# A change to a kernel

A Trainium2 kernel in raw Bass. Each change is traced through the code before it is run; then its result is given, and at the end why.

## The inputs

From the reference program:

~~~python
kernel_name = 'mk_flamingo_gated_d4_seqx_r8_5fb62d'
~~~

The reference program's inputs, by name, type and shape:

~~~text
x: float32 [4, 256, 256]
itok_BxS_13_99985: int32 [4, 256]
ctx_2048: float32 [4, 256, 256]
mask_Bx1xSxS_fk0: float32 [4, 1, 256, 256]
g_xattn: float32 [4]
g_ffn: float32 [4]
L0_ffn_gate_w: float32 [32, 256]
L0_ffn_Wg: float32 [32, 256, 96]
L0_ffn_Wu: float32 [32, 256, 96]
L0_ffn_Wd: float32 [32, 96, 256]
L0_ffn_cWg: float32 [16, 256, 128]
L0_ffn_cWu: float32 [16, 256, 128]
L0_ffn_cWd: float32 [16, 128, 256]
L1_xattn_Wq: float32 [256, 256]
L1_xattn_bq: float32 [256]
L1_xattn_Wkv: float32 [256, 512]
L1_xattn_bkv: float32 [512]
L1_xattn_Wp: float32 [256, 256]
L1_xattn_bp: float32 [256]
L1_ffn_gate_weight: float32 [128, 256]
L1_ffn_gate_up_proj: float32 [48, 192, 256]
L1_ffn_down_proj: float32 [48, 256, 96]
L1_ffn_old_to_new: int32 [128]
L2_xattn_Wq: float32 [256, 256]
L2_xattn_Wk: float32 [256, 256]
L2_xattn_Wv: float32 [256, 256]
L2_xattn_Wo: float32 [256, 256]
L2_xattn_gate: float32 [1, 32, 1, 1]
L2_ffn_gate_w: float32 [2, 256]
L2_ffn_w_gate: float32 [2, 1024, 256]
L2_ffn_w_up: float32 [2, 1024, 256]
L2_ffn_w_down: float32 [2, 256, 1024]
L3_ffn_w_gate: float32 [256, 8]
L3_ffn_w_gate_up: float32 [8, 256, 256]
L3_ffn_w_down: float32 [8, 128, 256]
L3_ffn_w_sh_gate_up: float32 [256, 1024]
L3_ffn_w_sh_down: float32 [512, 256]
~~~

## The kernel

This version passes the check below. Parts that the changes do not touch are left out, as marked.

~~~python
from contextlib import ExitStack
import numpy as np
import concourse.bass as bass
from concourse import mybir
F32 = mybir.dt.float32
F16 = mybir.dt.float16
I16 = mybir.dt.int16
I32 = mybir.dt.int32
ALU = mybir.AluOpType
ACT = mybir.ActivationFunctionType
AX = mybir.AxisListType
RMAX = bass.bass_isa.ReduceOp.max
P = 128
D = 256
KT = D // P
B, S = 4, 256
# ... lines 17 to 20 left out
FFN = {0: (0, 8), 1: (8, 40), 5: (48, 16), 7: (64, 12)}
# ... lines 22 to 37 left out
QUADS = KEPT // QUAD
CHUNKS = QUAD * CAP // P
QS = QUAD * CAP
EW = 2 * 2 * INTER3 + D
DOWN_PIECES = (((0, 0, 96), (1, 96, 128)), ((1, 0, 64), (2, 64, 128)), ((2, 0, 32), (3, 32, 64), (3, 64, 128)))
YS = 16.0
SMALL = 0.05
VOCAB_PER_EXPERT = 12500 // 4
XS = 16.0
WS = 64.0
CS = 256.0
HS = 16.0
GS = 256.0
KS = 64.0
XW = 1.0 / (XS * WS)
CW = 1.0 / (CS * WS)
VS = 16.0
PS = 1024.0
MAGIC = 1.5 * 2.0 ** 23
BIG = 3.0e38
F32_MIN = float(np.finfo(np.float32).min)
EPS = 1e-5
FP8_MAX = 448.0
HPG = 4
L2_HEADS, L2_DIM = 16, 16
L2_GROUPS = L2_HEADS // HPG
L2_UNITS = HPG * NT
L2_ALL = L2_GROUPS * L2_UNITS
S2_BUFS = 3
P2_BUFS = 5
P2T_BUFS = 6
P2_LAG = 4
P2_SCALE = 2.0 ** 24
L4_HEADS, L4_DIM = 32, 8
L4_GROUPS = L4_HEADS // HPG
L4_UNITS = HPG * B
L4_ALL = L4_GROUPS * L4_UNITS
P4_BUFS = 3
HL_BUFS = 4
# ... lines 77 to 82 stand in the diff
ADAPTER_VALUE_LAG = 10
ADAPTER_HEADS = (0, 2, 1, 3)
AMAX = 256.0
AW_COLS = {"l2q": 0, "l2k": 256, "l2v": 512, "l2p": 768, "l4q": 1024, "l4k": 1280, "l4v": 1536, "l4o": 1792}
AWN = 2048
def build(nc, w_blocks, w_experts, w_router, w_attn, x_in, ctxt, tok_ids, mask, g_all, l2_bias_rows, l2_bias_v,
          l4_gate, o2n_col, o2n_row, k_sel, k_rope, k_ident, k_ident16, k_tri, k_iota, k_slot, k_pick, out):
    ctx = ExitStack()
    with ctx:
        def sb(name, shape, dt=F32):
            return ctx.enter_context(nc.sbuf_tensor(name, shape, dt))
        def sem(name):
            return ctx.enter_context(nc.semaphore(name))
        s2_all = ctx.enter_context(nc.psum_tensor("s2_all", [P, 6, 512], F32))
        bank = [s2_all[:, i, :] for i in range(6)]
        s2 = [s2_all[:, 2 * i:2 * i + 2, :].rearrange("p a k -> p (a k)") for i in range(S2_BUFS)]
        bank += [ctx.enter_context(nc.psum_tensor(f"bank{i}", [P, 512], F32)) for i in range(6, 8)]
        bank16 = [b[:, :].bitcast(F16) for b in bank]
        bank_i16 = [b[:, :].bitcast(I16) for b in bank]
        x = sb("x", [P, NT, D])
        xn = sb("xn", [P, NT, D])
        xt_hi = sb("xt_hi", [P, KT, T], F16)
        xt_lo = sb("xt_lo", [P, KT, T], F16)
        c_hi = sb("c_hi", [P, KT, T], F16)
        c_lo = sb("c_lo", [P, KT, T], F16)
        aw_hi = sb("aw_hi", [P, KT, AWN], F16)
        aw_lo = sb("aw_lo", [P, KT, AWN], F16)
        rw_hi = sb("rw_hi", [P, KT, ROUTER_COLS], F16)
        rw_lo = sb("rw_lo", [P, KT, ROUTER_COLS], F16)
        w_in = sb("w_in", [P, RING, 3 * D])
        w_hi = sb("w_hi", [P, RING, 3 * D], F16)
        w_lo = sb("w_lo", [P, RING, 3 * D], F16)
        sel = sb("sel", [P, SEL_BLOCKS * P], F16)
        cwt = sb("cwt", [P, T], F16)
        ffbuf = sb("ffbuf", [P, 3 * T])
        silu = ffbuf[:, 0:T].rearrange("p (s c) -> p s c", s=2)
        gated = ffbuf[:, T:2 * T].rearrange("p (s c) -> p s c", s=2)
        hid = ffbuf[:, 2 * T:3 * T].rearrange("p (s c) -> p s c", s=2)
# ... lines 121 to 143 left out
        R = NT * D
# ... lines 145 to 174 left out
        akn = region[:, 4 * R:5 * R].rearrange("p (t d) -> p t d", t=NT)
        avn = region[:, 5 * R:6 * R].rearrange("p (t d) -> p t d", t=NT)
# ... lines 177 to 250 left out
        ln_xn = sem("ln_xn")
# ... lines 252 to 282 left out
        a2_qe = sem("a2_qe")
        a2_vt = sem("a2_vt")
# ... lines 285 to 293 left out
        a4_c = sem("a4_c")
        a4_ce = sem("a4_ce")
# ... lines 296 to 377 left out
        def resident_part(n):
            name, k, c = resident[n]
            src, hi, lo, scale = {"c": (ctxf, c_hi, c_lo, CS), "aw": (awf, aw_hi, aw_lo, WS),
                                  "rw": (rwf, rw_hi, rw_lo, WS)}[name]
            return src[:, k, c], hi[:, k, c], lo[:, k, c], scale
# ... lines 383 to 485 left out
        def _(pool):
# ... lines 487 to 502 left out
            def ffn(l):
                first, blocks = FFN[l]
                it0, it1 = first // RING, (first + blocks) // RING
# ... lines 506 to 552 left out
            def attention4():
                def stage_keys(g, kind, part):
                    s, c = g % 2, slice(g * 32, g * 32 + 32)
                    dst, done = staging[kind][s], (None, a4_kst, a4_akst)[kind]
                    v = (None, kn, akn)[kind][:, :, c].rearrange("p t (h d) -> p t h d", h=HPG)
# ... lines 558 to 581 left out
                def adapter_values():
                    pool.wait_ge(a4_gate, 1)
                    v = avn.rearrange("p t (h d) -> p t h d", d=L4_DIM)
# ... lines 585 to 588 left out
                    w = avn.rearrange("p t (g c) -> p (t g) c", c=HPG * L4_DIM)
# ... lines 590 to 627 left out
                pool.wait_ge(a4_ce, 8)
# ... lines 629 to 656 left out
                        adapter_maximum(n // 4)
                    if g + 1 < L4_GROUPS:
                        if u in (2, 3):
                            stage_queries(g + 1, u - 2)
                    if n < 2:
                        stage_keys(1, 1, n)
                    if n in (4, 5):
                        stage_keys(1, 2, n - 4)
                    if g + 2 < L4_GROUPS:
                        if u in (8, 9):
                            stage_keys(g + 2, 1, u - 8)
                        if u in (12, 13):
                            stage_keys(g + 2, 2, u - 12)
            for l in range(NLAYERS):
                if l == 5:
                    pool.wait_ge(s3_y, QUADS * CHUNKS)
                if l in FFN:
                    ffn(l)
                if l == 2:
                    attention2()
                if l == 3:
                    experts3()
                if l == 4:
                    attention4()
                if l == 0:
                    pool.wait_ge(f6_wmax, 1)
                    nc.gpsimd.partition_all_reduce(cmax[:, 1, :], cmax[:, 0, :], P, RMAX).then_inc(f6_all, 1)
        @block.tensor
        def _(pe):
            def mm3(outp, pairs, first=True, last=True):
                steps = [(a, c) for a, b, c, d in pairs] + [(a, d) for a, b, c, d in pairs] + \
                        [(b, c) for a, b, c, d in pairs]
                for n, (lhs, rhs) in enumerate(steps):
                    m = nc.tensor.matmul(outp, lhs, rhs, start=(first and n == 0),
                                         stop=(last and n == len(steps) - 1), skip_group_check=True)
                return m
            def transpose_xn(l):
                n = XT_ORDER.index(l)
# ... lines 695 to 700 stand in the diff
                    m.then_inc(xt_ps, 1)
                pe.wait_ge(xt_l, 4 * n + 4)
            def x_tile(i):
                return [(xt_hi[:, k, i * P:(i + 1) * P], xt_lo[:, k, i * P:(i + 1) * P]) for k in range(KT)]
            def router(l):
                c0, ne, _ = ROUTER[l]
                for i in range(NT):
                    pairs = [(*x_tile(i)[k], rw_hi[:, k, c0:c0 + ne], rw_lo[:, k, c0:c0 + ne]) for k in range(KT)]
                    m = mm3(bank[(6 if l in EXPERTS else 4) + i // 4][:, (i % 4) * P:(i % 4) * P + ne], pairs)
                m.then_inc(s_logit, 1)
            def transpose_weights(l):
                f = SELECTED.index(l)
                pe.wait_ge(s_ws, f + 1)
                for i in range(NT):
                    m = nc.tensor.transpose(bank16[6][:, i * P:(i + 1) * P], wsplit[:, i, :], ident16[:, :])
                m.then_inc(s_cwt_ps, 1)
            def turn_picks():
                for h in range(2):
                    pe.wait_ge(m_old, h + 1)
                    for i in range(4 * h, 4 * h + 4):
                        m = nc.tensor.transpose(bank16[6 - 2 * h][:, i * P:(i + 1) * P], old3[:, 2, i, :], ident16[:, :])
                    m.then_inc(m_oldt, 1)
            def count_picks():
                for h in range(2):
                    pe.wait_ge(m_oldc, h + 1)
                    for i in range(4 * h, 4 * h + 4):
                        m = nc.tensor.matmul(bank[7][:, i * KEPT:(i + 1) * KEPT], old3t[:, 2, i * P:(i + 1) * P], o2n_map,
                                             start=True, stop=True)
                m.then_inc(m_new, 1)
                pe.wait_ge(m_pick, 1)
                for i in range(NT):
                    c = slice(i * KEPT, (i + 1) * KEPT)
                    for j in range(i + 1):
                        m = nc.tensor.matmul(bank[5][:, c], tri[:, 0:P] if j == i else tri[:, P:2 * P],
                                             picks[:, j, :], start=(j == 0), stop=(j == i))
                m.then_inc(m_cum, 1)
            def turn_weights():
                pe.wait_ge(m_old, 3)
# ... lines 739 to 750 left out
            def ffn(l):
                first, blocks = FFN[l]
                it0, it1 = first // RING, (first + blocks) // RING
                def gate_up(it, k, fresh):
# ... lines 755 to 759 left out
                    for a in range(PRODUCTS[l]):
                        pairs = [(w_hi[:, s, (2 * a + kk) * P:(2 * a + kk + 1) * P],
# ... lines 762 to 764 left out
                        m = mm3(bank[2 * h + a][:, :], pairs)
                    m.then_inc(s_gu, 1)
                def combine(it, k):
                    h = k % 2
                    pe.wait_ge(s_silu, it * UNITS + (k + 1))
                    c = it * (RING * P) + (k // 2 - first) * P
# ... lines 771 to 773 left out
                def down(it, k):
                    s, h, d0 = k // 2, k % 2, PRODUCTS[l] * D
                    pe.wait_ge(s_hl, it * UNITS + (k + 1))
                    for t in range(4):
# ... lines 778 to 780 left out
                        m = mm3(bank[4 + i // 2][:, (i % 2) * D:(i % 2 + 1) * D], [pair], first=False, last=False)
# ... lines 782 to 808 left out
            def experts3():
# ... lines 810 to 840 left out
                def gate_up(q):
# ... lines 842 to 847 left out
                    for a in range(2):
                        for j in range(QUAD):
                            hi, lo = expert_weights(QUAD * q + j)
                            sl = slice(j * CAP, (j + 1) * CAP)
                            pairs = []
                            for k in range(KT):
                                c = slice((2 * k + a) * INTER3, (2 * k + a + 1) * INTER3)
                                pairs.append((hi[:, c], lo[:, c], xe[q % 2][:, 0, k, sl], xe[q % 2][:, 1, k, sl]))
                            m = mm3(bank[a][0:INTER3, sl], pairs)
                    m.then_inc(s3_u, 1)
                def down(q):
                    pe.wait_ge(s3_hl, q + 1)
                    for c in (0, 2, 1):
                        for j, s0, s1 in DOWN_PIECES[c]:
# ... lines 862 to 865 left out
                            m = mm3(bank[c % 2][s0:s1, (c // 2) * D:(c // 2 + 1) * D], [pair])
# ... lines 867 to 908 left out
            def ffn_out(l):
                first, blocks = FFN[l]
                halves = 2 * blocks
                def gate_up(n):
                    blk, h = first + n // 2, n % 2
# ... lines 914 to 916 left out
                    if n > 1:
                        pe.wait_ge(s_hid, 2 * first + n - 1)
                    for a in range(PRODUCTS[l]):
                        pairs = [(w_hi[:, s, (2 * a + kk) * P:(2 * a + kk + 1) * P],
# ... lines 921 to 923 left out
                        m = mm3(bank[2 * h + a][:, :], pairs)
                    m.then_inc(s_gu, 1)
                def down(n):
                    blk, h, d0 = first + n // 2, n % 2, PRODUCTS[l] * D
                    s = blk % RING
                    e, fresh, _ = expert_of(l, n // 2)
                    pe.wait_ge(s_hl, 2 * first + n + 1)
# ... lines 931 to 934 left out
                    for t in range(4):
# ... lines 936 to 938 left out
                        m = mm3(bank[4 + i // 2][:, (i % 2) * D:(i % 2 + 1) * D], [pair], first=fresh and i % 2 == 0, last=False)
                    m.then_inc(blk_done, 1)
                gate_up(0)
                if l in ROUTER:
                    router(l)
                gate_up(1)
                for n in range(1, halves):
                    if n + 1 < halves:
                        gate_up(n + 1)
                    down(n - 1)
                down(halves - 1)
            def c_tile(i):
                return [(c_hi[:, k, i * P:(i + 1) * P], c_lo[:, k, i * P:(i + 1) * P]) for k in range(KT)]
            def project(tile, bank0, name, done, copied=None):
                w0 = AW_COLS[name]
                for i in range(NT):
                    if copied is not None and i % 2 == 0:
                        pe.wait_ge(copied, i // 2 + 1)
                    pairs = [(*tile(i)[k], aw_hi[:, k, w0:w0 + D], aw_lo[:, k, w0:w0 + D]) for k in range(KT)]
                    m = mm3(bank[bank0 + i // 2][:, (i % 2) * D:(i % 2 + 1) * D], pairs)
                    if i % 2:
                        m.then_inc(done, 1)
            def output_projection(l, name):
                pe.wait_ge(G[l, "free"], {2: L2_GROUPS + 1, 4: 2 * L4_GROUPS}[l])
                for b in range(4):
                    k, h = b // 2, b % 2
                    for j in range(4):
                        m = nc.tensor.transpose(bank[b][:, j * P:(j + 1) * P],
                                                on[:, 4 * h + j, k * P:(k + 1) * P], ident[:, :])
                    m.then_inc(G[l, "ot"], 1)
                pe.wait_ge(G[l, "ol"], 4)
                project(x_tile, 4, name, G[l, "y"])
            def context2():
                project(c_tile, 0, "l2k", a2_k)
                w0 = AW_COLS["l2v"]
                for b in range(4):
                    c, h = b // 2, b % 2
                    pairs = [(aw_hi[:, k, w0 + c * P:w0 + (c + 1) * P], aw_lo[:, k, w0 + c * P:w0 + (c + 1) * P],
                              c_hi[:, k, h * HALF:(h + 1) * HALF], c_lo[:, k, h * HALF:(h + 1) * HALF])
                             for k in range(KT)]
                    pe.wait_ge(a2_ke, b + 1)
# ... lines 980 to 989 stand in the diff
                for i in range(NT):
                    for c in range(KT):
# ... lines 992 to 997 stand in the diff
                        pe.wait_ge(G[2, "staged"], g + 1)
                    if n == 0 and isinstance(g, int) and g == 0:
                        pe.wait_ge(a2_q0, 1)
                    else:
                        pe.wait_ge(G[2, "te"], g * 2 + n)
                    for i in range(NT):
                        m = nc.tensor.transpose(bank16[7][:, i * P:(i + 1) * P],
                                                staging[n][s][:, i, :, :].rearrange("p h c -> p (h c)"), ident16[:, :])
                    m.then_inc(G[2, "tp"], 1)
                def scores(n):
                    g, v = n // L2_UNITS, n % L2_UNITS
                    s, r, i = g % 2, 32 * (v // NT), v % NT
                    if v == 0:
                        pe.wait_ge(G[2, "te"], g * 2 + 2)
                    for h in range(2):
                        m = nc.tensor.matmul(bank[2 * (n % S2_BUFS) + h][:, :], turned[s][0][r:r + 32, i * P:(i + 1) * P],
                                             turned[s][1][r:r + 32, h * HALF:(h + 1) * HALF], start=True, stop=True)
                    m.then_inc(G[2, "s"], 1)
                def values(n):
                    g, v = n // L2_UNITS, n % L2_UNITS
                    s, h, i = g % 2, v // NT, v % NT
                    pe.wait_ge(p2_turned[n % P2_BUFS], n // P2_BUFS * 16 + 16)
                    if v == 0:
                        pe.wait_ge(G[2, "free"], g + 1)
                    for k in range(NT):
                        m = nc.tensor.matmul(bank[6][:, i * 64 + h * 16:i * 64 + (h + 1) * 16],
                                             p2_t[n % P2T_BUFS][:, k * P:(k + 1) * P],
                                             v2_st[:, s, k, h * 16:(h + 1) * 16],
                                             start=(k == 0), stop=(k == NT - 1), skip_group_check=True)
# ... lines 1027 to 1032 stand in the diff
                    g, v = n // L2_UNITS, n % L2_UNITS
                    pe.wait_ge(G[2, "exp"], n + 1)
                    if n + S2_BUFS < L2_ALL:
                        scores(n + S2_BUFS)
                    if n >= P2_LAG:
                        values(n - P2_LAG)
                    if g + 1 < L2_GROUPS and v in (8, 16):
                        turn_group(g + 1, 1 - g % 2, v // 8 - 1)
                for n in range(L2_ALL - P2_LAG, L2_ALL):
                    values(n)
                output_projection(2, "l2p")
            def attention4():
                project(x_tile, 4, "l4k", a4_p)
                project(x_tile, 0, "l4q", a4_p)
                pe.wait_ge(a4_e, 2)
                project(x_tile, 0, "l4v", a4_p)
                def scores(n, k):
                    if n < L4_ALL:
                        g, u = n // L4_UNITS, n % L4_UNITS
                        s, i, pair = g % 2, u // 2, u % 2
                        b = i // 2
                        q_t, k_t, ak_t = turned[s]
                        if u == 0:
                            pe.wait_ge(a4_akt, 16 * (g + 1))
                            pe.wait_ge(a4_kt, 16 * (g + 1))
                            pe.wait_ge(a4_qt, 16 * (g + 1))
                        if n > 1:
                            pe.wait_ge(G[4, "chain"], n - 1)
                    def score(a_, h):
                        r = 32 * (2 * pair + h)
                        return nc.tensor.matmul(bank[2 * (n % 2) + h][:, a_ * S:(a_ + 1) * S],
                                                q_t[r:r + 32, i * P:(i + 1) * P],
                                                (k_t, ak_t)[a_][r:r + 32, b * S:(b + 1) * S],
                                                start=True, stop=True, skip_group_check=True)
                    if n < L4_ALL:
                        for a_, h in ((0, 0), (0, 1), (1, 0)):
                            score(a_, h)
                    if 0 <= k < L4_ALL:
                        adapter_score(k, 0)
# ... lines 1072 to 1075 left out
                def values(n):
# ... lines 1077 to 1084 left out
                    for h in range(2):
# ... lines 1086 to 1088 left out
                        pairs = []
                        for k in range(2):
                            w = (2 * h + k) * P
                            pairs.append((p4_t[n % P4T_BUFS][:, w:w + P], p4_t[n % P4T_BUFS][:, HALF + w:HALF + w + P],
                                          v9[:, 0, 2 * b + k, v], v9[:, 1, 2 * b + k, v]))
                        m = mm3(bank[6 + half][:, c:c + VC], pairs)
# ... lines 1095 to 1107 left out
                def adapter_values(k, parts):
# ... lines 1109 to 1116 left out
                    for qt in parts:
# ... lines 1118 to 1126 left out
                        else:
                            hl = pa_hl[n_split(k) % AHL_BUFS]
                            pairs = []
                            for kt in range(2):
                                w = kt * S + qt * P
                                pairs.append((hl[:, w:w + P], hl[:, HALF + w:HALF + w + P],
                                              ahl[:, 0, 2 * b + kt, v], ahl[:, 1, 2 * b + kt, v]))
                            mm = mm3(o, pairs)
# ... lines 1135 to 1140 left out
                    scores(n + 2, n - ADAPTER_LAG)
                    if 0 <= n - VALUE_LAG < L4_ALL:
                        values(n - VALUE_LAG)
                    k = n - ADAPTER_VALUE_LAG
                    if k > 0 and whole(k - 1):
                        adapter_values(k - 1, (1,))
                    if 0 <= k < L4_ALL:
                        adapter_values(k, (0,) if whole(k) else (0, 1))
                output_projection(4, "l4o")
            def fp8_gemm():
                for h in range(2):
                    pe.wait_ge(f6_xq, h + 1)
                    for k in range(KT):
                        for i in range(4):
                            m = nc.tensor.transpose(bank16[4 + 2 * h + k][:, i * P:(i + 1) * P],
                                                    xq6[:, 4 * h + i, k * P:(k + 1) * P], ident16[:, :])
                    m.then_inc(f6_tp, 1)
                    pe.wait_ge(f6_tc, h + 1)
                    pe.wait_ge(f6_wq, 1)
                    for i in range(4 * h, 4 * h + 4):
                        b = i // 2
                        for k in range(KT):
                            m = nc.tensor.matmul(bank[i][:, k * D:(k + 1) * D], xt_hi[:, k, i * P:(i + 1) * P],
                                                 cq6[:, k, b * D:(b + 1) * D], start=True, stop=True,
                                                 skip_group_check=True)
                    m.then_inc(f6_mm, 1)
            pe.wait_ge(s_first, 16 * FIRST_LOADS)
            pe.wait_ge(s_setup, 1)
            for l in range(NLAYERS):
                if l == 1:
                    pe.wait_ge(s_setup, 1 + len(resident))
                if l in XT_ORDER:
                    transpose_xn(l)
                if l in SELECTED or l == 3:
                    router(l)
                if l == 1:
                    context2()
                if l == 3:
# ... lines 1179 to 1185 stand in the diff
                    attention2()
                if l == 4:
                    attention4()
                if l == 6:
                    fp8_gemm()
        @block.scalar
        def _(act):
            def norm(l):
                act.wait_ge(ln_var, l + 1)
                nc.scalar.activation(std[:, :], moments[:, :, 1], ACT.Sqrt, bias=eps[:, :]).then_inc(ln_std, 1)
            def transpose_xn(l):
                n = XT_ORDER.index(l)
                for b in range(4):
                    act.wait_ge(xt_ps, 4 * n + b + 1)
                    nc.scalar.activation(xt_hi[:, b // 2, (b % 2) * HALF:(b % 2 + 1) * HALF], bank[b][:, :],
                                         ACT.Copy, scale=XS).then_inc(xt_h, 1)
            def router(l):
                n = list(ROUTER).index(l)
                ne = ROUTER[l][1]
                act.wait_ge(s_rexp_in, n + 1)
                nc.scalar.activation(expo[:, :, 0:ne], expo[:, :, 0:ne], ACT.Exp).then_inc(s_rexp, 1)
            def ffn(l):
                f = SELECTED.index(l)
                first, blocks = FFN[l]
                it0, it1 = first // RING, (first + blocks) // RING
                def gate(it, k, fresh):
                    h = k % 2
                    act.wait_ge(s_gu, it * UNITS + (k + 1))
                    if not fresh:
                        act.wait_ge(s_gated, it * UNITS + (k - 1 - SKIPPED))
                    nc.scalar.activation(silu[:, h, :], bank[2 * h][:, :], ACT.Silu, scale=XW).then_inc(s_silu, 1)
                def hidden(it, k, fresh):
                    h = k % 2
                    act.wait_ge(s_hid, it * UNITS + (k + 1))
                    if not fresh:
                        act.wait_ge(blk_done, it * UNITS + (k - 1))
                    nc.scalar.activation(hid_hi[:, h, :], hid[:, h, :], ACT.Copy).then_inc(s_hh, 1)
                gate(it0, 0, True)
                act.wait_ge(s_cwt_ps, f + 1)
                nc.scalar.activation(cwt[:, :], bank16[6], ACT.Copy).then_inc(s_cwt, 1)
# ... lines 1226 to 1233 left out
            def ffn_out(l):
                first, blocks = FFN[l]
                halves = 2 * blocks
                def gate(n):
                    h = n % 2
                    act.wait_ge(s_gu, 2 * first + n + 1)
                    if n > 1:
                        act.wait_ge(s_hid, 2 * first + n - 1)
                    nc.scalar.activation(silu[:, h, :], bank[2 * h][:, :], ACT.Silu, scale=XW).then_inc(s_silu, 1)
                def hidden(n):
                    h = n % 2
                    act.wait_ge(s_hid, 2 * first + n + 1)
                    if n > 1:
                        act.wait_ge(blk_done, 2 * first + n - 1)
                    nc.scalar.activation(hid_hi[:, h, :], hid[:, h, :], ACT.Copy).then_inc(s_hh, 1)
# ... lines 1249 to 1251 left out
                for n in range(halves):
# ... lines 1253 to 1257 left out
                    if l == 0 and n < UNITS:
                        if n == 0:
                            act.wait_ge(s_const, 16 * LOADS)
                        src, hi, lo, scale = resident_part(n)
                        nc.scalar.activation(hi, src, ACT.Copy, scale=scale).then_inc(s_setup_act, 1)
            def tokens3():
                act.wait_ge(ln_xn, 4 * NT)
                nc.scalar.activation(x16[0], xn[:, :, :], ACT.Copy, scale=XS).then_inc(s3_xh, 1)
            def experts3():
                def gather_high(q):
                    for k in range(KT):
                        act.wait_ge(s3_g, 2 * q + k + 1)
                        if q > 1:
                            act.wait_ge(s3_u, q - 1)
                        nc.scalar.activation(xe[q % 2][:, 0, k, :], bank[2 + k][:, 0:QS], ACT.Copy).then_inc(s3_gh, 1)
                def weights_high(q):
                    for e in range(QUAD * q, QUAD * (q + 1)):
                        act.wait_ge(we_land[e % QUAD], 16 * (q + 1))
                        if q > 1:
                            act.wait_ge(s3_y, CHUNKS * (q - 1))
                        nc.scalar.activation(expert_weights(e)[0], w_in[:, e % QUAD, 0:EW], ACT.Copy, scale=WS
                                             ).then_inc(we_hi, 1)
                gather_high(0)
                act.wait_ge(m_oldt, 3)
                for a in range(2):
                    m = nc.scalar.activation(old3t[:, a, :], bank16[4 + 2 * a], ACT.Copy)
                m.then_inc(m_oldc, 1)
                for q in range(QUADS):
                    act.wait_ge(s3_u, q + 1)
                    if q > 1:
                        act.wait_ge(s3_hid, q - 1)
                    nc.scalar.activation(silu3[q % 2], bank[0][0:INTER3, 0:QS], ACT.Silu, scale=XW).then_inc(s3_silu, 1)
                    act.wait_ge(s3_hid, q + 1)
                    if q > 1:
                        act.wait_ge(s3_y, CHUNKS * (q - 1))
                    nc.scalar.activation(hid_hi[0:INTER3, q % 2, 0:QS], hid3[q % 2], ACT.Copy).then_inc(s3_hh, 1)
                    if q + 1 < QUADS:
                        weights_high(q + 1)
                        gather_high(q + 1)
                    for c in range(CHUNKS):
                        act.wait_ge(s3_y, CHUNKS * q + (2, 3, 3)[c])
                        act.wait_ge(s3_ws, q + 1)
                        if c == 2:
                            act.wait_ge(s3_yl, CHUNKS * q + 1)
                        if q > 1:
                            act.wait_ge(s3_c, q - 1)
                        nc.scalar.activation(y16[q % 2][:, 0, c, :], bank[c % 2][:, (c // 2) * D:(c // 2 + 1) * D], ACT.Copy,
                                             scale=w_slot[:, q % 2, c:c + 1]).then_inc(s3_yh, 1)
            def output_projection(l):
                for b in range(4):
                    act.wait_ge(G[l, "ot"], b + 1)
# ... lines 1309 to 1320 stand in the diff
                    nc.scalar.activation(kraw[:, 2 * b:2 * b + 2, :].rearrange("p t d -> p (t d)"), bank[b][:, :],
                                         ACT.Copy, scale=CW).then_inc(a2_ke, 1)
                for b in range(4):
                    act.wait_ge(a2_v, b + 1)
                    c, h = b // 2, b % 2
                    nc.scalar.activation(vt[:, c, h * HALF:(h + 1) * HALF], bank[b][:, :], ACT.Identity,
                                         bias=bias_v[:, c:c + 1], scale=CW).then_inc(a2_vt, 1)
            def attention2():
                act.wait_ge(a2_vtp, 1)
                for n in range(2):
# ... lines 1331 to 1336 stand in the diff
                for n in range(2):
                    copy_group(0, 0, n)
                for n in range(L2_ALL):
                    g, v = n // L2_UNITS, n % L2_UNITS
                    s, h, i = g % 2, v // NT, v % NT
                    act.wait_ge(G[2, "nb"], n + 1)
                    if n >= P2_BUFS:
                        act.wait_ge(p2_turned[n % P2_BUFS], n // P2_BUFS * 16)
                    nc.scalar.activation(p2[n % P2_BUFS], s2[n % S2_BUFS], ACT.Exp,
                                         bias=small[:, 1, s * L2_UNITS + v:s * L2_UNITS + v + 1],
                                         scale=scale_g[s][:, 0, i, h:h + 1],
                                         accum_out=small[:, 2, s * L2_UNITS + v:s * L2_UNITS + v + 1]
                                         ).then_inc(G[2, "exp"], 1)
                    if g + 1 < L2_GROUPS and v in (10, 18):
                        copy_group(g + 1, 1 - s, v // 8 - 1)
                output_projection(2)
            def attention4():
                act.wait_ge(ln_xn, 4 * NT + 1)
                act.dma_start(mask_sb, mask).then_inc(a4_mask, 16)
                def out(b0, dst, scale, n):
                    for b in range(4):
                        act.wait_ge(a4_p, 4 * n - 3 + b)
                        m = nc.scalar.activation(dst(b), bank[b0 + b][:, :], ACT.Copy, scale=scale)
                    m.then_inc(a4_e, 1)
                def flat(y):
                    return lambda b: y[:, 2 * b:2 * b + 2, :].rearrange("p t d -> p (t d)")
                def v_hi(b):
                    return v9[:, 0, 2 * b:2 * b + 2, :].rearrange("p t (h c) -> p (t h) c", c=VC)[:, :, 0:L4_DIM]
                out(4, flat(kn), XW, 1)
                out(0, flat(qn), XW / float(np.sqrt(L4_DIM)), 2)
                for b in range(4):
                    act.wait_ge(a4_p, 8 + b + 1)
                    m = nc.scalar.activation(v_hi(b), bank[b][:, :].rearrange("p (k d) -> p k d", d=L4_DIM),
                                             ACT.Copy, scale=XW * VS)
                m.then_inc(a4_e, 1)
                def adapter_exponential(k):
                    act.wait_ge(a4_as, k + 1)
                    if whole(k):
                        j = n_whole(k)
                        if j >= PA_BUFS:
                            act.wait_ge(a4_apv, k + 1 - PA_BUFS * HPG)
                        nc.scalar.activation(pa_t[j % PA_BUFS], bank[4 + k % 2][:, :], ACT.Exp, scale=1.0 / KS
                                             ).then_inc(a4_aexp, 1)
                    else:
# ... lines 1381 to 1383 left out
                        nc.scalar.activation(pa_hl[j % AHL_BUFS][:, 0:HALF], bank[4 + k % 2][:, :], ACT.Exp, scale=1.0 / KS)
                        nc.scalar.activation(bank[4 + k % 2][:, :], bank[4 + k % 2][:, :], ACT.Exp, scale=1.0 / KS
                                             ).then_inc(a4_ahi, 1)
                def exp_bias(n):
                    c = n // L4_UNITS % 2 * 64 + 2 * (n % L4_UNITS)
                    act.wait_ge(G[4, "chain"], n + 1)
                    nc.scalar.activation(small[:, 1, c:c + 2], small[:, 0, c:c + 2], ACT.Identity, scale=-1.0,
                                         bias=ln_ps[:, :]).then_inc(G[4, "nb"], 1)
                exp_bias(0)
                for n in range(L4_ALL + ADAPTER_LAG):
                    if n < L4_ALL:
                        g, u = n // L4_UNITS, n % L4_UNITS
                        act.wait_ge(G[4, "nb"], n + 1)
                        if n >= P4_BUFS:
                            act.wait_ge(a4_lo, n + 1 - P4_BUFS)
                        for h in range(2):
                            c = g % 2 * 64 + 2 * u + h
                            m = nc.scalar.activation(p4[n % P4_BUFS][:, h, :], masked[:, n % 2, h, :], ACT.Exp,
                                                     bias=small[:, 1, c:c + 1], scale=1.0)
                        m.then_inc(G[4, "exp"], 1)
                        if n + 1 < L4_ALL:
                            exp_bias(n + 1)
                    if n < L4_ALL and act_casts(n):
                        act.wait_ge(G[4, "exp"], n + 1)
                        if n >= HL_BUFS:
                            act.wait_ge(p4_turned[n % HL_BUFS], 16 * (n // HL_BUFS))
                        nc.scalar.activation(p4_hl[n % HL_BUFS][:, 0:HALF], p4[n % P4_BUFS].rearrange("p h k -> p (h k)"),
                                             ACT.Copy).then_inc(a4_hia, 1)
                    if n >= ADAPTER_LAG:
                        adapter_exponential(n - ADAPTER_LAG)
                output_projection(4)
            def fp8_gemm():
                act.wait_ge(ln_xn, 6 * NT + 1)
                for h in range(2):
                    act.wait_ge(f6_tp, h + 1)
                    for k in range(KT):
                        m = nc.scalar.activation(xt_hi[:, k, h * HALF:(h + 1) * HALF], bank16[4 + 2 * h + k][:, 0:HALF],
                                                 ACT.Copy)
                    m.then_inc(f6_tc, 1)
            def selector_load(l):
# ... lines 1424 to 1430 stand in the diff
                if l in SELECTED:
                    selector_load(l)
                if l == 3:
                    act.wait_ge(ln_xn, 3 * NT + 1)
                    act.dma_start(o2n_r, o2n_row.partition_broadcast(P)).then_inc(s_map, 16)
                    act.dma_start(o2n_c, o2n_col).then_inc(s_map, 16)
                    act.dma_start(iota, k_iota.partition_broadcast(P)).then_inc(s_map, 16)
                    act.dma_start(tri, k_tri).then_inc(s_map, 16)
                    act.dma_start(slot_no[:, :], k_slot.partition_broadcast(P)).then_inc(s_map, 16)
                    act.dma_start(pick3[:, :, :], k_pick).then_inc(s_map, 16)
                if l in XT_ORDER:
                    transpose_xn(l)
                if l == 3:
                    tokens3()
                    for h in range(2):
                        act.wait_ge(m_oldt, h + 1)
                        c = slice(h * HALF, (h + 1) * HALF)
                        nc.scalar.activation(old3t[:, 2, c], bank16[6 - 2 * h][:, c], ACT.Copy).then_inc(m_oldc, 1)
                if l in SELECTED or l == 3:
                    router(l)
                if l == 1:
                    context2()
                if l == 3:
                    experts3()
# ... lines 1455 to 1461 stand in the diff
                    attention2()
                if l == 4:
                    attention4()
                if l == 6:
                    fp8_gemm()
        @block.vector
        def _(dve):
            n_own = [0]
            def link(ins):
                n_own[0] += 1
                ins.then_inc(s_v, 1)
                dve.wait_ge(s_v, n_own[0])
            def measure(l, i0, i1):
                for i in range(i0, i1):
                    m = nc.vector.bn_stats(stats[:, i, :], x[:, i, :])
                if i1 == NT:
                    link(m)
            def norm(l):
                for i in range(NT):
                    m = nc.vector.bn_aggr(moments[:, i, :], stats[:, i, :])
                m.then_inc(ln_var, 1)
                dve.wait_ge(ln_std, l + 1)
                link(nc.vector.reciprocal(rstd[:, :], std[:, :]))
                for i in range(NT):
                    nc.vector.tensor_scalar(xn[:, i, :], x[:, i, :], moments[:, i, 0:1], rstd[:, i:i + 1],
                                            ALU.subtract, ALU.mult).then_inc(ln_xn, 1)
            def transpose_xn(l):
                n = XT_ORDER.index(l)
                for b in range(4):
                    c = slice((b % 2) * HALF, (b % 2 + 1) * HALF)
                    dve.wait_ge(xt_h, 4 * n + b + 1)
                    nc.vector.scalar_tensor_tensor(out=xt_lo[:, b // 2, c], in0=bank[b][:, :], scalar=XS,
                                                   in1=xt_hi[:, b // 2, c], op0=ALU.mult, op1=ALU.subtract
                                                   ).then_inc(xt_l, 1)
            def id_router():
                dve.wait_ge(s_setup_act, 1)
                link(nc.vector.tensor_scalar(g_ffn[:, :], g_tanh[:, :], 1.0 / (HS * WS), None, ALU.mult))
                nc.vector.tensor_scalar(g_att[:, :], g_tanh[:, :], CW, None, ALU.mult)
# ... lines 1500 to 1683 left out
            def ffn(l):
                f = SELECTED.index(l)
                first, blocks = FFN[l]
                it0, it1 = first // RING, (first + blocks) // RING
# ... lines 1688 to 1710 left out
                for h in range(2):
                    dve.wait_ge(blk_done, 2 * (first + blocks) - 1 + h)
# ... lines 1713 to 1719 left out
            def ffn_out(l):
                first, blocks = FFN[l]
                halves, last_expert = 2 * blocks, len(EXPERTS[l]) - 1
                def hidden(n):
                    h = n % 2
                    dve.wait_ge(s_silu, 2 * first + n + 1)
                    if n > 1:
                        dve.wait_ge(s_hh, 2 * first + n - 1)
                    nc.vector.scalar_tensor_tensor(out=hid[:, h, :], in0=bank[2 * h + PRODUCTS[l] - 1][:, :], scalar=XW * HS,
                                                   in1=silu[:, h, :], op0=ALU.mult, op1=ALU.mult).then_inc(s_hid, 1)
                def hidden_low(n):
                    h = n % 2
                    dve.wait_ge(s_hh, 2 * first + n + 1)
                    nc.vector.tensor_tensor(hid_lo[:, h, :], hid[:, h, :], hid_hi[:, h, :], ALU.subtract).then_inc(s_hl, 1)
                def take(e, h):
                    blk = sum(EXPERTS[l][:e + 1])
                    dve.wait_ge(blk_done, 2 * (first + blk) - 1 + h)
# ... lines 1737 to 1749 left out
                def low_part(n):
                    src, hi, lo, scale = resident_part(n)
                    dve.wait_ge(s_setup_act, n + 2)
                    nc.vector.scalar_tensor_tensor(out=lo, in0=src, scalar=scale, in1=hi, op0=ALU.mult,
# ... lines 1754 to 1799 left out
            def context2(k):
# ... lines 1801 to 1804 left out
                if k == 0:
                    dve.wait_ge(a2_vt, 4)
# ... lines 1807 to 1824 left out
                if k == 5:
                    link(nc.vector.tensor_scalar(step, step, 1.0 / 127.0, 1e-8, ALU.mult, ALU.max))
                    link(nc.vector.reciprocal(inv, step))
                    link(nc.vector.tensor_scalar(step, step, KS, None, ALU.mult))
# ... lines 1829 to 1832 left out
            def attention2():
# ... lines 1834 to 1844 left out
                m.then_inc(a2_qe, 1)
                dve.wait_ge(a2_qe, 1)
# ... lines 1847 to 1855 left out
                link(nc.vector.tensor_scalar(step, step, 1.0 / KS, None, ALU.mult))
# ... lines 1857 to 1887 left out
            def attention4():
# ... lines 1889 to 1926 left out
                def maxima(n):
# ... lines 1928 to 1937 left out
                    for h in range(2):
                        m = nc.vector.tensor_tensor_reduce(out=masked[:, n % 2, h, :],
                                                           in0=bank[2 * (n % 2) + h][:, 0:S],
                                                           in1=mask_sb[:, b, q, :], scale=1.0, scalar=F32_MIN,
# ... lines 1942 to 2168 left out
~~~

## The check

Each version is built for the chip and then run in the instruction-level simulator with its race detector on. The run must end, and the outputs must be finite and agree with the reference within bounds. A version can fail by a data race, a semaphore race, a deadlock, NaN or inf, wrong values, a read of memory that it has not written, or a refusal by the build. The simulator fills memory that was never written with NaN and refuses most reads of bytes that still belong to an earlier tile. The race detector takes semaphore waits and drains, with what follows from them, as order. Queue order serves between TensorE's matmuls and transposes, except in the row-tile case below; on another engine it does not order a compute instruction's write after an earlier compute instruction's read, whatever the distance. It also counts as data races, when nothing orders them, two engines on one PSUM bank and 32-partition quadrant, reads included; two matmuls from different row tiles of one tiling mode into one bank and quadrant; and two Pool instructions in which different Q7 cores both read or both write the same 16 partitions, the cores being counted from each operand's start partition. A wait on an engine's compute instruction covers its earlier compute instructions. Most reads of SBUF or PSUM bytes last written under another tensor's name are refused, padding included.

## Change 1, to the kernel above

~~~diff
--- before.py
+++ after.py
@@ -77,6 +77,7 @@
 P4T_BUFS = 6
 PA_BUFS = 2
 AHL_BUFS = 4
+CTX_BANKS = (0, 1, 2, 0, 1, 2, 3, 0)
 VALUE_LAG = 5
 ADAPTER_LAG = 7
 LOW_LAG = 9
@@ -695,6 +696,8 @@
                 for b in range(4):
                     k, h = b // 2, b % 2
                     pe.wait_ge(ln_xn, l * NT + 4 * h + 4)
+                    if l == 2 and b < 3:
+                        pe.wait_ge(a4_ce, b + 1)
                     for j in range(4):
                         m = nc.tensor.transpose(bank[b][:, j * P:(j + 1) * P],
                                                 xn[:, 4 * h + j, k * P:(k + 1) * P], ident[:, :])
@@ -980,10 +983,16 @@
                     m = mm3(bank[b][:, :], pairs)
                     m.then_inc(a2_v, 1)
                 pe.wait_ge(a2_vt, 4)
-            def context4():
-                project(c_tile, 0, "l4k", a4_c, copied=a2_vt)
-                project(c_tile, 0, "l4v", a4_c, copied=a4_ce)
-                pe.wait_ge(a4_ce, 8)
+            def context4(first, end):
+                for u in range(first, end):
+                    w0 = AW_COLS["l4k" if u < 4 else "l4v"]
+                    if u == 7:
+                        pe.wait_ge(a4_ce, 4)
+                    for n in range(2):
+                        i = 2 * (u % 4) + n
+                        pairs = [(*c_tile(i)[k], aw_hi[:, k, w0:w0 + D], aw_lo[:, k, w0:w0 + D]) for k in range(KT)]
+                        m = mm3(bank[CTX_BANKS[u]][:, n * D:(n + 1) * D], pairs)
+                    m.then_inc(a4_c, 1)
             def attention2():
                 project(x_tile, 0, "l2q", a2_q)
                 pe.wait_ge(a2_vi, 1)
@@ -992,6 +1001,8 @@
                         m = nc.tensor.transpose(bank16[4 + i // 4][:, (i % 4) * D + c * P:(i % 4) * D + (c + 1) * P],
                                                 vint[:, c, i * P:(i + 1) * P], ident16[:, :])
                 m.then_inc(a2_vtp, 1)
+                pe.wait_ge(a2_qe, 1)
+                context4(3, 8)
                 pe.wait_ge(a2_v16, 1)
                 def turn_group(g, s, n):
                     if n == 0:
@@ -1027,6 +1038,7 @@
                     m.then_inc(G[2, "pv"], 1)
                 for n in range(2):
                     turn_group(0, 0, n)
+                pe.wait_ge(a4_ce, 8)
                 for n in range(S2_BUFS):
                     scores(n)
                 for n in range(L2_ALL):
@@ -1179,7 +1191,7 @@
                     experts3()
                 if l in SELECTED:
                     ffn(l)
-                    context4()
+                    context4(0, 3)
                 if l in EXPERTS:
                     ffn_out(l)
                 if l == 2:
@@ -1309,12 +1321,12 @@
                     k, c = b // 2, slice((b % 2) * HALF, (b % 2 + 1) * HALF)
                     nc.scalar.activation(xt_hi[:, k, c], bank[b][:, :], ACT.Identity,
                                          scale=small[:, 3, 64 + k:65 + k] if l == 2 else CS).then_inc(G[l, "oh"], 1)
-            def context4():
-                for n in range(2):
-                    for b in range(4):
-                        act.wait_ge(a4_c, 4 * n + b + 1)
-                        nc.scalar.activation((akn, avn)[n][:, 2 * b:2 * b + 2, :].rearrange("p t d -> p (t d)"), bank[b][:, :],
-                                             ACT.Copy, scale=CW * (KS, 1.0)[n]).then_inc(a4_ce, 1)
+            def context4(first, end):
+                for u in range(first, end):
+                    n, b = u // 4, u % 4
+                    act.wait_ge(a4_c, u + 1)
+                    nc.scalar.activation((akn, avn)[n][:, 2 * b:2 * b + 2, :].rearrange("p t d -> p (t d)"),
+                                         bank[CTX_BANKS[u]][:, :], ACT.Copy, scale=CW * (KS, 1.0)[n]).then_inc(a4_ce, 1)
             def context2():
                 for b in range(4):
                     act.wait_ge(a2_k, b + 1)
@@ -1331,6 +1343,7 @@
                     m = nc.scalar.activation(v16[:, 4 * n:4 * n + 4, :].rearrange("p t d -> p (t d)"), bank16[4 + n],
                                              ACT.Copy)
                 m.then_inc(a2_v16, 1)
+                context4(3, 8)
                 def copy_group(g, s, n):
                     act.wait_ge(G[2, "tp"], g * 2 + (n + 1))
                     nc.scalar.activation(turned[s][n], bank16[7], ACT.Copy).then_inc(G[2, "te"], 1)
@@ -1424,7 +1437,11 @@
                 first, blocks = FFN[l]
                 act.dma_start(sel[:, 0:blocks * P], k_sel[:, first * P:(first + blocks) * P]).then_inc(s_sel, 16)
             for l in range(NLAYERS):
+                if l == 2:
+                    context4(0, 2)
                 norm(l)
+                if l == 2:
+                    context4(2, 3)
                 if l == 0:
                     act.wait_ge(s_first, 16 * FIRST_LOADS)
                     nc.scalar.activation(g_tanh[:, :], g_raw[:, :], ACT.Tanh).then_inc(s_setup_act, 1)
@@ -1455,7 +1472,6 @@
                     nc.scalar.activation(gate4[:, :], gate4[:, :], ACT.Tanh).then_inc(a4_gate, 1)
                 if l in SELECTED:
                     ffn(l)
-                    context4()
                 if l in EXPERTS:
                     ffn_out(l)
                 if l == 2:
~~~

### Trace

1. Hunks, in order.
 - New constant `CTX_BANKS = (0, 1, 2, 0, 1, 2, 3, 0)`.
 - PE `transpose_xn`: at l == 2, b = 0, 1, 2 waits `a4_ce` 1, 2, 3 before writing banks 0, 1, 2.
 - PE `context4(first, end)`: units 0..7 over `c_hi`/`c_lo` and `aw_hi`/`aw_lo`, each incrementing `a4_c`; u == 7 waits `a4_ce` 4. The old `a4_ce` 8 wait at its end and the `copied` waits go.
 - PE `attention2`: waits `a2_qe` 1, then `context4(3, 8)`.
 - PE: `a4_ce` 8 wait before the first scores.
 - PE layer 1: only `context4(0, 3)`.
 - ACT `context4(first, end)`: reads `bank[CTX_BANKS[u]]`, writes akn/avn, increments `a4_ce`.
 - ACT `attention2`: `context4(3, 8)` after `a2_v16`.
 - ACT layer loop at l == 2: units 0, 1 before `norm`, unit 2 after; the layer 1 call is removed.

2. Is the arithmetic unchanged? Unit u=0 uses tiles i=0,1 in halves 0 and 1 of its bank; u=3 uses i=6,7; u=4 uses l4v and i=0,1; u=7 uses i=6,7. ACT writes `2 * b:2 * b + 2` with b=u%4: u=3 gives akn rows 6,7, u=4 gives avn rows 0,1, u=7 gives avn rows 6,7. The scale index n=u//4 gives CW*KS, then CW. All of it matches the old loops. The output is [P, 512] on both sides.

3. Two groups share a bank. The second half's first matmul has start=True and clears the bits of the whole 2 KiB bank. The Trainium skill (PSUM page) says bits are cleared, not data, and half 0 is already complete, so nothing is lost.

4. PE layer 1, units 0..2 into banks 0, 1, 2 after `ffn(1)`. Are the gate/up readers done? The last `down` waits `s_hl` for the last k, which follows `s_hid` and the silu read. The old first writes stood at this point, and their `copied=a2_vt` waits added nothing: `context2` had already ended with `pe.wait_ge(a2_vt, 4)`. The `s_hl` wait is the closing line.

5. PE layer 2, transposes. Bank 0 holds unit 0 until ACT copies it.
 - b=0 waits `a4_ce` 1, b=1 waits 2, b=2 waits 3: each is exactly the reader of that bank.
 - b=3 has no wait. Bank 3 received no context unit; its last readers belong to `ffn(1)`. DVE reads there precede its layer 2 norm, and `pe.wait_ge(ln_xn, 24)` covers them. The ACT side of `ffn(1)` was closed in step 4.
 - ACT reading bank 2 (unit 2) runs beside PE on banks 0 and 1, which are different banks.

6. Deadlock at the layer boundary? ACT's order is: `a4_c` 1, `a4_c` 2, `ln_var` 3, sqrt, `a4_c` 3, then `transpose_xn`. PE issues all three units before waiting on `ln_xn` or `a4_ce`. DVE norm(2) needs `ln_std` 3, which needs ACT past units 0 and 1, both already issued by PE. PE b=2 needs `a4_ce` 3, which ACT gives before it asks for `xt_ps`. No cycle appears in the printed lines. A DVE wait on `a4_ce` inside unprinted layer 1 lines would matter, but none is printed.

7. What else did the removed `a4_ce` 8 wait cover?
 - It stood for all ACT work of layer 1. ACT's `xt_hi` writes of layer 2 wait on `xt_ps`, a PE increment after all `ffn(1)` matmuls, so the old `xt_hi` reads are done.
 - Banks 4 and 5 are next written by the vint transposes in `attention2`, after DVE's layer 1 output reads, which `ln_xn` orders.

8. PE `attention2`. `project(x_tile, 0, "l2q", a2_q)` fills banks 0..3, once `pe.wait_ge(xt_l, 4 * n + 4)` has closed the transposes' readers. Then `a2_qe` 1 guards unit 3 in bank 0, 4 in bank 1, 5 in bank 2 and 6 in bank 3. Who reads the query banks? ACT `attention2` starts with `a2_vtp` and banks 4 and 5 only, so the reader is DVE. Its increment is `m.then_inc(a2_qe, 1)`, and a wait on an engine's compute instruction covers its earlier compute instructions. The loop itself (1834-1844) is left out, as are 1847-1855; no printed line reads banks 0..3 after the increment.

9. Can `a2_qe` be waited for too early? PE has already issued `a2_q` and `a2_vtp`. If the hidden DVE head waited even for `a2_v16`, ACT gives that before its own `context4(3, 8)`. No circular wait is visible.

10. Bank reuse inside units 3..7. Unit 7 returns to bank 0 after unit 3. `pe.wait_ge(a4_ce, 4)` stands before it, and ACT's fourth increment is unit 3's copy. ACT waits `a4_c` 4 for that, already issued. Unit 6 in bank 3 needs no earlier context copy. The last value of both `a4_c` and `a4_ce` is 3 + 5 = 8.

11. First scores. Scores 0, 1, 2 write banks 0..5. Banks 0..3 were read by ACT for units 4..7, so the new `pe.wait_ge(a4_ce, 8)` closes them; banks 4 and 5 are closed by `a2_v16`. `turn_group` writes bank 7 only, so it may run beside ACT's copies. Its n=1 call waits `te` 1, from `copy_group(0, 0, 0)`, which ACT reaches after five copies whose matmuls are all issued earlier on PE. That wait is met.

12. Semaphore races: `a4_ce` is incremented by ACT alone and `a4_c` by PE alone, both in order, with no clears printed. Pool's `a4_ce` 8 in attention4 is still met.

13. Destinations: akn and avn are now written later, still before their layer 4 readers. Any layer 2 user of those bytes between the old and new positions would have clobbered or misread them before; only a buffer live during layer 2 could matter, and the old layer 1 write would already have destroyed one filled earlier. A temporary both filled and dead inside layer 2 before the akn read would have broken akn in the passing version.

14. Sources: `c_hi`/`c_lo` are now read during `attention2`. They are separate `sb` tensors, and no printed line writes them by name after setup. Any view placed over them sits in the left-out 121-250. The l4k and l4v columns of `aw_hi`/`aw_lo` are needed in layer 4, so they are intact.

15. Operands: ACT reads PSUM fp32 and writes SBUF, TensorE writes fp32 PSUM; both are legal. No new space is taken.

16. Weighing: no fault follows from a printed line. The riskiest new access is unit 3's write to bank 0 over the query projection, closed by `pe.wait_ge(a2_qe, 1)`; next is unit 7 over unit 3, closed by `a4_ce` 4. What stays open is the unprinted DVE reads and aliasing. The forecast is a pass.

Verdict before the run: it passes the check (chance of passing: 84 in 100).

### Result

The version passed the check. It also gave the right result on a Trainium2 chip.

## Why change 1 passed

A near version failed with a data race:

~~~text
PsumBankConflict: PSUM bank conflict (core 0): PE WRITE(s2_all) and the earlier Activation READ(s2_all) both use PSUM bank 2, partitions 0-31, and nothing orders them: the earlier instruction is Activation instruction #226 and engine PE is only synchronized with Activation instructions through #225.
Prior Instruction I-14510 : ACT Activation wait:S[a4_c]>=3 out=[dt.float32@region_set+9216:[[12288, 128], [1, 512]]] in=[dt.float32@s2_all_set+1024:[[3072, 128], [1, 512]], 0, 0.00390625, 0] func=ActivationFunctionType.Copy  update:S[a4_ce]++1
[cut]
~~~

From that version to this one:

~~~diff
--- before.py
+++ after.py
@@ -697,4 +697,6 @@
                     k, h = b // 2, b % 2
                     pe.wait_ge(ln_xn, l * NT + 4 * h + 4)
+                    if l == 2 and b < 3:
+                        pe.wait_ge(a4_ce, b + 1)
                     for j in range(4):
                         m = nc.tensor.transpose(bank[b][:, j * P:(j + 1) * P],
~~~

The easiest place to break is layer 2's `transpose_xn` on PE. The change removes the closing `pe.wait_ge(a4_ce, 8)` from PE's `context4`, and layer 1 issues only `context4(0, 3)`. Units 0, 1 and 2 therefore sit in banks 0, 1 and 2 until ACT copies them.

ACT copies units 0 and 1 before `norm(l)` and unit 2 after it. The wait on `ln_xn` reaches ACT through `ln_std`, so it covers only ACT work up to the Sqrt. That already protects banks 0 and 1, but not bank 2.

The near version shows this. Its message names ACT instruction #226, `wait:S[a4_c]>=3`, reading `s2_all_set+1024`, which at 512 words per bank is bank 2. PE is synchronized only through #225, likely the Sqrt.

The two added lines supply the order. At b = 2, `pe.wait_ge(a4_ce, b + 1)` waits for 3, the increment of exactly that copy, before the transposes write bank 2.

The deciding rule comes from the message: an unordered PE write and ACT read on one bank and quadrant conflict. The Trainium skill's PSUM page says the same of the hardware, which raises `PSUM_COLLISION` instead of arbitrating. This version also gave the right result on a chip; the near version's chip behaviour is not run.

The trace in hindsight. The forecast was right. Step 5 decided it: b = 0, 1, 2 wait for `a4_ce` 1, 2, 3, each the reader of that bank, and the near run confirms the third is needed. Step 6 gives ACT's order, Sqrt before unit 2's copy, which explains why `ln_xn` stops short. Steps 8, 9, 13 and 14 rested on left-out lines: the DVE query readers, DVE's waits and possible views over shared bytes. The simulator pass and the correct chip output show no fault from them in these runs.

To carry over. When a drain of PSUM banks is split and its closing wait removed, check for each next writer of a bank that its wait reaches the last reader of that bank. A wait that reaches another engine indirectly covers only what that engine issued before the signalling instruction, here the Sqrt and not the copy after it.
